# A change to a kernel

A Trainium2 kernel in Tile for eight cores. Each change is traced through the code before it is run; then its result is given, and at the end why.

## The inputs

From the reference program:

~~~python
kernel_name = 'mk_macaron_d1_jaxref_r8_24dc01'
~~~

The reference program's inputs, by name, type and shape, before any split over the cores:

~~~text
L0_attn_x: bfloat16 [4, 512, 128]
L0_attn_Wk: bfloat16 [128, 128]
L0_attn_Wq: bfloat16 [128, 128]
L0_attn_Wv: bfloat16 [128, 128]
L0_attn_Wa: bfloat16 [128, 128]
L0_attn_Wb: bfloat16 [128, 128]
L0_ffn_Wqkv: bfloat16 [6, 128, 3072]
L0_ffn_q_scale: bfloat16 [6, 64]
L0_ffn_k_scale: bfloat16 [6, 64]
L0_ffn_Wo: bfloat16 [6, 1024, 128]
L0_ffn_ln_g: bfloat16 [6, 128]
L0_ffn_ln_b: bfloat16 [6, 128]
L0_ffn_W1: bfloat16 [6, 128, 682]
L0_ffn_b1: bfloat16 [6, 682]
L0_ffn_W2: bfloat16 [6, 341, 128]
L0_ffn_b2: bfloat16 [6, 128]
~~~

## The kernel

This version passes the check below.

~~~python
import numpy as np
import ml_dtypes
import concourse.bass as bass
from concourse import mybir
BF = mybir.dt.bfloat16
F32 = mybir.dt.float32
AF = mybir.ActivationFunctionType
OP = mybir.AluOpType
AX = mybir.AxisListType
BFN = ml_dtypes.bfloat16
DEPTH = 6
NH = 34
MB = 162
EXP_SET = "natural_log_exp_and_others"
GELU_SET = "gelu_and_others"
GROUPS = [list(range(8))]
def input_shard_spec():
    return {"L0_attn_x": (("core_a", "core_b"), None, None)}
def _tables():
    half = np.arange(0, 64, 2, dtype=np.float64)
    inv_freq = 1.0 / 10000.0 ** (half / 64)
    base = (half + 0.4 * 64) / (1.4 * 64)
    def rot(pos, inv, mul):
        m = np.zeros((64, 64))
        th = pos * inv_freq
        sc = base ** (pos / 16.0)
        sc = (1.0 / sc if inv else sc) * mul
        i = np.arange(32)
        m[i, i] = np.cos(th) * sc
        m[i, i + 32] = -np.sin(th) * sc
        m[i + 32, i + 32] = np.cos(th) * sc
        m[i + 32, i] = np.sin(th) * sc
        out = np.zeros((128, 128))
        out[:64, :64] = m.T
        out[64:, 64:] = m.T
        return out
    rope = np.zeros((3, 128, 32, 128))
    for p in range(32):
        rope[0, :, p, :] = rot(p, False, 8.0)
        rope[1, :, p, :] = rot(p, True, 1.0)
        rope[2, :, p, :] = rot(p - 32, True, 1.0)
    t = {"rope": rope.reshape(3, 128, 32 * 128).astype(BFN)}
    NEG = -1e30
    i = np.arange(32)[:, None]
    j = np.arange(32)[None, :]
    prev = np.where(j >= i, 0.0, NEG)
    own = np.where(j <= i, 0.0, NEG)
    ms = np.zeros((2, 128, 64))
    for par in range(2):
        for w in range(4):
            pv = np.full((32, 32), NEG) if (par == 0 and w == 0) else prev
            ms[par, w * 32:(w + 1) * 32, :32] = pv
            ms[par, w * 32:(w + 1) * 32, 32:] = own
    t["pt"] = ms.astype(BFN)
    t["flag"] = np.stack([np.zeros((128, 1)), np.ones((128, 1))]).astype(np.float32)
    sel = np.zeros((128, 8, 32))
    for b in range(8):
        for e in range(2):
            sel[e * 64:(e + 1) * 64, b, 2 * b + e] = 1.0
    selT = np.zeros((128, 2, 8, 128))
    for b in range(8):
        for e in range(2):
            selT[2 * b + e, 0, b, e * 64:(e + 1) * 64] = 1.0
            selT[32 + 2 * b + e, 1, b, e * 64:(e + 1) * 64] = 1.0
    oneh = np.zeros((128, 4, MB))
    for i in range(4):
        oneh[i, i, :] = 1.0
    cen = np.eye(128) - 1.0 / 128
    one = np.full((128, 128), 1.0 / 128)
    t["csta"] = np.concatenate([np.eye(128), cen, one, sel.reshape(128, 256)], axis=1).astype(BFN)
    t["cstb"] = np.concatenate([selT.reshape(128, 2048), oneh.reshape(128, 4 * MB)], axis=1).astype(BFN)
    t["cstf"] = np.concatenate([np.eye(128), cen, one], axis=1).astype(np.float32)
    return t
def kernel(tc, ins, outs):
    nc = tc.nc
    out = outs[0]
    tb = {k: nc.inline_tensor(v, name="tbl_" + k) for k, v in _tables().items()}
    pid = nc.partition_id()
    par = pid % 2
    ACT, DVE, PE = mybir.EngineType.Activation, mybir.EngineType.DVE, mybir.EngineType.PE
    from contextlib import ExitStack
    with ExitStack() as es:
        cp = es.enter_context(tc.tile_pool(name="const", bufs=1))
        wk = es.enter_context(tc.tile_pool(name="work", bufs=2))
        st = es.enter_context(tc.tile_pool(name="state", bufs=2))
        ps = es.enter_context(tc.tile_pool(name="psb", bufs=3, space=bass.MemoryType.PSUM))
        pss = es.enter_context(tc.tile_pool(name="pss", bufs=2, space=bass.MemoryType.PSUM))
        def big():
            return ps.tile([128, 1024], F32, name="big")
        def sm():
            return pss.tile([128, 512], F32, name="sm")
        x_in = ins["L0_attn_x"]
        xr = x_in[0]
        xt = cp.tile([128, 2, 128], BF, name="xt")
        xh = cp.tile([NH, 128], BF, name="xh")
        csta = cp.tile([128, 128 * 3 + 256], BF, name="csta")
        cstb = cp.tile([128, 2048 + 4 * MB], BF, name="cstb")
        cstf = cp.tile([128, 384], F32, name="cstf")
        flag = cp.tile([128, 1], F32, name="flag")
        ptab0 = cp.tile([128, 64], BF, name="ptab0")
        ptab1 = cp.tile([128, 64], BF, name="ptab1")
        wp = es.enter_context(tc.tile_pool(name="wq", bufs=3))
        wq_tiles = []
        def load_wq(k):
            if k < 2 * DEPTH:
                t_ = wp.tile([128, 3072], BF, name="wqkv")
                nc.sync.dma_start(out=t_[:], in_=ins["L0_ffn_Wqkv"][k % DEPTH])
                wq_tiles.append(t_)
        rope = [cp.tile([128, 32, 128], BF, name=f"rope{i}") for i in range(3)]
        w1 = [cp.tile([128, 682], BF, name=f"w1_{l}") for l in range(DEPTH)]
        wo = [cp.tile([128, 8, 128], BF, name=f"wo{l}") for l in range(DEPTH)]
        w2 = [cp.tile([114, 3, 128], BF, name=f"w2_{l}") for l in range(DEPTH)]
        vrow = cp.tile([24, 128], BF, name="vrow")
        btab = cp.tile([128, DEPTH, 2, 128], BF, name="btab")
        b2t = cp.tile([128, DEPTH, 128], BF, name="b2t")
        nc.vector.memset(btab[:], 0.0)
        nc.vector.memset(b2t[:], 0.0)
        nc.sync.dma_start(out=xt[:], in_=xr[bass.ds(par * 256, 256), :].rearrange("(t p) d -> p t d", p=128))
        nc.sync.dma_start(out=xh[:], in_=xr[bass.ds(par * 222, NH), :])
        nc.sync.dma_start(out=csta[:], in_=tb["csta"][:])
        nc.sync.dma_start(out=cstf[:], in_=tb["cstf"][:])
        for i, k in enumerate(["L0_ffn_q_scale", "L0_ffn_k_scale"]):
            for e in range(2):
                nc.gpsimd.dma_start(out=vrow[6 * i:6 * i + 6, e * 64:(e + 1) * 64], in_=ins[k][:, :])
        nc.gpsimd.dma_start(out=vrow[12:18, :], in_=ins["L0_ffn_ln_g"][:, :])
        nc.gpsimd.dma_start(out=vrow[18:24, :], in_=ins["L0_ffn_ln_b"][:, :])
        nc.sync.dma_start(out=flag[:], in_=tb["flag"][bass.ds(par, 1)].rearrange("o p c -> (o p) c"))
        load_wq(0)
        nc.sync.dma_start(out=cstb[:], in_=tb["cstb"][:])
        for i in (1, 2, 0):
            nc.sync.dma_start(out=rope[i][:], in_=tb["rope"][i].rearrange("p (a b) -> p a b", b=128))
        nc.sync.dma_start(out=ptab0[:], in_=tb["pt"][bass.ds(par, 1)].rearrange("o p c -> (o p) c"))
        nc.sync.dma_start(out=ptab1[:], in_=tb["pt"][1])
        for i, r0 in enumerate((0, 114, 227)):
            nc.gpsimd.dma_start(out=btab[i:i + 1, :, :, 0:114], in_=ins["L0_ffn_b1"][:, :].rearrange("l (h f) -> l h f", h=2)[:, :, r0:r0 + 114].unsqueeze(0))
        nc.gpsimd.dma_start(out=b2t[3:4, :, :], in_=ins["L0_ffn_b2"][:, :].unsqueeze(0))
        load_wq(1)
        for l in range(DEPTH):
            nc.sync.dma_start(out=wo[l][:], in_=ins["L0_ffn_Wo"][l].rearrange("(b p) m -> p b m", p=128))
            nc.sync.dma_start(out=w1[l][:], in_=ins["L0_ffn_W1"][l])
            for i, r0 in enumerate((0, 114, 227)):
                nc.sync.dma_start(out=w2[l][:, i, :], in_=ins["L0_ffn_W2"][l][r0:r0 + 114, :])
        wat = {}
        for k in ("Wk", "Wq", "Wv", "Wa", "Wb"):
            wat[k] = cp.tile([128, 128], BF, name="at_" + k)
            nc.sync.dma_start(out=wat[k][:], in_=ins["L0_attn_" + k][:, :])
        ident = csta[:, 0:128]
        cen = csta[:, 128:256]
        onesd = csta[:, 256:384]
        sel = csta[:, 384:640].rearrange("p (b m) -> p b m", b=8)
        selT = cstb[:, 0:2048].rearrange("p (k b m) -> p k b m", k=2, b=8)
        oneh = cstb[:, 2048:2048 + 4 * MB].rearrange("p (l m) -> p l m", l=4)
        identf = cstf[:, 0:128]
        cenf = cstf[:, 128:256]
        onesf = cstf[:, 256:384]
        epsn = cp.tile([128, 1], F32, name="epsn")
        nc.vector.memset(epsn[:], 1e-5)
        lnb8 = cp.tile([128, 1], F32, name="lnb8")
        nc.vector.memset(lnb8[:], float(8.0 * np.log(2.0)))
        rrt = [cp.tile([128, 160], BF, name=f"rr{t}") for t in range(2)]
        sqq1 = cp.tile([128, 8, 160], BF, name="sqq1")
        for t in range(2):
            nc.vector.memset(rrt[t][:], 0.0)
        nc.vector.memset(sqq1[:], 0.0)
        qsf = cp.tile([128, 2, DEPTH], F32, name="qsf")
        qinv = cp.tile([128, 2, DEPTH], F32, name="qinv")
        tmpq = cp.tile([128, 2, DEPTH], F32, name="tmpq")
        selq = cp.tile([128, 2, DEPTH, 8, 32], BF, name="selq")
        lng = cp.tile([128, 2, DEPTH], F32, name="lng")
        lnbz = cp.tile([128, DEPTH, 3, 32], BF, name="lnbz")
        nc.vector.memset(lnbz[:], 0.0)
        def prep_vec():
            vp = pss.tile([128, 1024], BF, name="smt", tag="sm")
            nc.tensor.transpose(vp[:, 0:24], vrow[:], ident[0:24, 0:24])
            nc.vector.tensor_copy(qsf[:].rearrange("p a l -> p (a l)"), vp[:, 0:12])
            nc.vector.tensor_copy(lng[:].rearrange("p a l -> p (a l)"), vp[:, 12:24])
            nc.vector.tensor_tensor(tmpq[:], qsf[:], qsf[:], OP.mult)
            nc.vector.tensor_scalar(tmpq[:], tmpq[:], float(2.0 ** -80), float(2.0 ** -39), OP.is_lt, OP.mult)
            nc.vector.tensor_tensor(qsf[:], qsf[:], tmpq[:], OP.add)
            nc.vector.tensor_tensor(tmpq[:], qsf[:], qsf[:], OP.mult)
            nc.vector.reciprocal(qinv[:], tmpq[:])
        def prep_lnb():
            for i in range(3):
                nc.vector.tensor_copy(lnbz[:, :, i, i], lng[:, 1, :])
        def prep_sel(l):
            for i in range(2):
                nc.vector.tensor_scalar(selq[:, i, l], sel, qinv[:, i, l:l + 1], None, OP.mult)
        def prep_ffn(l):
            bp = sm()
            for h in range(2):
                for i, r0 in enumerate((0, 114, 227)):
                    nc.tensor.matmul(bp[0:32, h * 128:h * 128 + 114], lnbz[:, l, i, :], w1[l][:, h * 341 + r0:h * 341 + r0 + 114], start=(i == 0), stop=(i == 2))
            bv = btab[0:3, l, :, 0:114]
            nc.vector.tensor_tensor(bv, bv, bp[0:3, 0:256].rearrange("p (h f) -> p h f", h=2)[:, :, 0:114], OP.add)
            nc.vector.tensor_scalar(w1[l][:], w1[l][:], lng[:, 0, l:l + 1], None, OP.mult)
            nc.vector.memset(w2[l][0:1, 2, :], 0.0)
        XF = cp.tile([128, 290], F32, name="XF")
        def load_x():
            tp = pss.tile([128, 1024], BF, name="smt", tag="sm")
            nc.tensor.transpose(tp[:, 0:NH], xh[:], ident[0:NH, 0:NH])
            nc.tensor.transpose(tp[:, NH:NH + 128], xt[:, 0, :], ident)
            nc.tensor.transpose(tp[:, NH + 128:NH + 256], xt[:, 1, :], ident)
            nc.vector.tensor_copy(XF[:], tp[:, 0:290])
        def rstd_of(var_ps, n, tag):
            pool = cp if tag == "m" else wk
            lv = pool.tile([128, n], F32, name="lv" + tag, tag="lv" + tag)
            nc.scalar.activation(lv[:], var_ps, AF.Ln, bias=epsn[:])
            rs = pool.tile([128, n], F32, name="rs" + tag, tag="rs" + tag)
            nc.scalar.activation(rs[:], lv[:], AF.Exp, scale=-0.5)
            return rs
        def ln_fm(dst, src, n):
            xc = sm()
            nc.tensor.matmul(xc[:, 0:n], cenf, src, start=True, stop=True)
            sq = cp.tile([128, n], F32, name="lnsq", tag="lnsq")
            nc.scalar.activation(sq[:], xc[:, 0:n], AF.Square)
            vp = sm()
            nc.tensor.matmul(vp[:, 0:n], onesf, sq[:], start=True, stop=True)
            rs = rstd_of(vp[:, 0:n], n, "m")
            nc.vector.tensor_tensor(dst, xc[:, 0:n], rs[:], OP.mult)
        class Tile_:
            def __init__(self, t, l, X, Xm, Xn, sh):
                self.t, self.l, self.X, self.Xm, self.Xn, self.sh = t, l, X, Xm, Xn, sh
                self.w = wq_tiles[sh["k"]]
                self.nk = 160 if t else 128
                self.k0 = 128 * t
                self.ko = 32 if t else 0
            def K(self):
                xs, rawk, w, l = self.sh["xs"], self.sh["rawk"], self.w, self.l
                pk = big()
                c0 = self.k0 + self.ko
                for b in range(8):
                    nc.tensor.matmul(pk[:, b * 128:(b + 1) * 128], w[:, 1024 + b * 128:1024 + (b + 1) * 128], xs[:, c0:c0 + 128], start=True, stop=True)
                if self.t:
                    ph = sm()
                    for b in range(8):
                        nc.tensor.matmul(ph[:, b * 32:(b + 1) * 32], w[:, 1024 + b * 128:1024 + (b + 1) * 128], xs[:, 128:160], start=True, stop=True)
                nc.scalar.activation(rawk[:, :, c0:c0 + 128], pk[:].rearrange("p (b c) -> p b c", b=8), AF.Identity, scale=qsf[:, 1, l:l + 1])
                if self.t:
                    nc.vector.tensor_scalar(rawk[:, :, 128:160], ph[:, 0:256].rearrange("p (b c) -> p b c", b=8), qsf[:, 1, l:l + 1], None, OP.mult)
            def SK(self):
                rawk, sqk, l, nk = self.sh["rawk"], self.sh["sqk"], self.l, self.nk
                a, e = self.k0, self.k0 + nk
                nc.vector.tensor_tensor(sqk[:, :, a:e], rawk[:, :, a:e], rawk[:, :, a:e], OP.mult)
            def NK(self):
                rawk, sqk, l, nk = self.sh["rawk"], self.sh["sqk"], self.l, self.nk
                a, e = self.k0, self.k0 + nk
                self.n2 = sm()
                for b in range(8):
                    nc.tensor.matmul(self.n2[32:64, 0:nk], selq[:, 1, l, b, :], sqk[:, b, a:e], start=(b == 0), stop=(b == 7))
            def Q(self):
                xs, w, l = self.sh["xs"], self.w, self.l
                m0 = 32 + 128 * self.t
                p = big()
                for b in range(8):
                    nc.tensor.matmul(p[:, b * 128:(b + 1) * 128], w[:, b * 128:(b + 1) * 128], xs[:, m0:m0 + 128], start=True, stop=True)
                self.rawq = wk.tile([128, 8, 128], BF, name="rawq")
                nc.scalar.activation(self.rawq[:].rearrange("p b c -> p (b c)"), p[:], AF.Identity, scale=qsf[:, 0, l:l + 1])
            def SQ(self):
                l, nk, rawq = self.l, self.nk, self.rawq
                if self.t:
                    sqq = sqq1
                    nc.vector.tensor_tensor(sqq1[:, :, 32:160], rawq[:], rawq[:], OP.mult)
                else:
                    sqq = wk.tile([128, 8, 128], BF, name="sqq0", bufs=1)
                    nc.vector.tensor_tensor(sqq[:], rawq[:], rawq[:], OP.mult)
                self.sqq = sqq
            def NQ(self):
                l, nk, sqq = self.l, self.nk, self.sqq
                for b in range(8):
                    nc.tensor.matmul(self.n2[0:32, 0:nk], selq[:, 0, l, b, :], sqq[:, b, :], start=(b == 0), stop=(b == 7))
                self.nf = wk.tile([64, 160], F32, name="nf")
                nc.vector.tensor_scalar(self.nf[:, 0:nk], self.n2[0:64, 0:nk], 1e-24, None, OP.max)
            def NR(self):
                nk = self.nk
                lnn = wk.tile([64, 160], F32, name="lnn")
                nc.scalar.activation(lnn[:, 0:nk], self.nf[:, 0:nk], AF.Ln, scale=65536.0)
                nc.scalar.activation(rrt[self.t][0:64, 0:nk], lnn[:, 0:nk], AF.Exp, bias=lnb8[0:64], scale=-0.5)
            def V(self, hh):
                if hh == 0:
                    self.v2 = wk.tile([128, 4, 512], BF, name="v2")
                xs, w = self.sh["xs"], self.w
                p = big()
                for wl in (2 * hh, 2 * hh + 1):
                    g = 4 * self.t + wl
                    for e in range(2):
                        wv = w[:, 2048:3072].rearrange("p (b f) -> p b f", f=128)[:, :, e * 64:(e + 1) * 64]
                        nc.tensor.matmul(p[e * 64:(e + 1) * 64, (wl % 2) * 512:(wl % 2) * 512 + 512], xs[:, g * 32:g * 32 + 64], wv, start=True, stop=True)
                nc.scalar.activation(self.v2[:, 2 * hh:2 * hh + 2, :], p[:].rearrange("p (a b) -> p a b", a=2), AF.Copy)
            def V0(self):
                self.V(0)
            def V1(self):
                self.V(1)
            def HK(self):
                rawk, rr = self.sh["rawk"], rrt[self.t]
                c0 = self.k0 + self.ko
                if self.t:
                    ph = sm()
                    for b in range(8):
                        nc.tensor.matmul(ph[:, b * 32:(b + 1) * 32], selT[:, 1, b, :], rr[:, 0:32], start=True, stop=True)
                    rh = rawk[:, :, 128:160]
                    nc.vector.tensor_tensor(rh, rh, ph[:, 0:256].rearrange("p (b c) -> p b c", b=8), OP.mult)
                p = big()
                for b in range(8):
                    nc.tensor.matmul(p[:, b * 128:(b + 1) * 128], selT[:, 1, b, :], rr[:, self.ko:self.ko + 128], start=True, stop=True)
                rk = rawk[:, :, c0:c0 + 128]
                nc.vector.tensor_tensor(rk, rk, p[:].rearrange("p (b c) -> p b c", b=8), OP.mult)
            def HQ(self):
                p = big()
                for b in range(8):
                    nc.tensor.matmul(p[:, b * 128:(b + 1) * 128], selT[:, 0, b, :], rrt[self.t][:, self.ko:self.ko + 128], start=True, stop=True)
                rq = self.rawq[:].rearrange("p b c -> p (b c)")
                nc.vector.tensor_tensor(rq, rq, p[:], OP.mult)
            def rope_(self, ri, srcv, dst, on_act):
                p = big()
                for i in range(32):
                    nc.tensor.matmul(p[:, i * 32:(i + 1) * 32], rope[ri][:, i, :], srcv[:, :, :, i], start=True, stop=True)
                src = p[:].rearrange("p (i c) -> p c i", i=32)
                if on_act:
                    nc.scalar.activation(dst, src, AF.Copy)
                else:
                    nc.vector.tensor_copy(dst, src)
            def RP(self):
                self.kk = wk.tile([128, 8, 4, 64], BF, name="kk")
                g0 = 4 * self.t
                rw = self.sh["rawk"][:].rearrange("p b (w i) -> p b w i", i=32)
                self.rope_(2, rw[:, :, g0:g0 + 4, :], self.kk[:].rearrange("p b w j -> p (b w) j")[:, :, 0:32], True)
            def RO(self):
                g0 = 4 * self.t
                rw = self.sh["rawk"][:].rearrange("p b (w i) -> p b w i", i=32)
                self.rope_(1, rw[:, :, g0 + 1:g0 + 5, :], self.kk[:].rearrange("p b w j -> p (b w) j")[:, :, 32:64], True)
            def RQ(self):
                self.qq = wk.tile([128, 8, 4, 32], BF, name="qq")
                self.rope_(0, self.rawq[:].rearrange("p b (w i) -> p b w i", i=32), self.qq[:].rearrange("p b w i -> p (b w) i"), True)
            def scores(self, last):
                mS = ptab1 if self.t else ptab0
                S = big()
                for e in range(2):
                    nc.tensor.matmul(S[:, e * 512:(e + 1) * 512].rearrange("p (b j) -> p b j", j=64), ident, mS[:].unsqueeze(1).to_broadcast([128, 8, 64]), start=True, stop=False)
                for b in range(8):
                    for wl in range(4):
                        for e in range(2):
                            r0 = e * 64
                            oc = e * 512 + b * 64
                            nc.tensor.matmul(S[wl * 32:wl * 32 + 32, oc:oc + 64], self.qq[r0:r0 + 64, b, wl, :], self.kk[r0:r0 + 64, b, wl, :], start=False, stop=(last and b == 7))
                return S
            def S1(self):
                S = self.scores(True)
                self.nmax = wk.tile([128, 16], BF, name="nmax")
                nc.vector.tensor_reduce(self.nmax[:], S[:].rearrange("p (h j) -> p h j", j=64), AX.X, OP.max, negate=True)
            def S2(self):
                self.S = self.scores(False)
            def EX(self):
                S = self.S
                for e in range(2):
                    nc.tensor.matmul(S[:, e * 512:(e + 1) * 512].rearrange("p (b j) -> p b j", j=64), ident, self.nmax[:, e * 8:(e + 1) * 8].unsqueeze(2).to_broadcast([128, 8, 64]), start=False, stop=True)
                self.P = wk.tile([128, 2, 64, 8], BF, name="P")
                nc.scalar.activation(self.P[:].rearrange("p e j b -> p e b j"), S[:].rearrange("p (e b j) -> p e b j", e=2, j=64), AF.Exp)
            def SM(self):
                P = self.P
                den = wk.tile([128, 16], F32, name="den")
                rden = wk.tile([128, 16], BF, name="rden")
                nc.vector.tensor_reduce(den[:].rearrange("p (e b) -> p e b", e=2), P[:].rearrange("p e j b -> p e b j"), AX.X, OP.add)
                with nc.allow_low_precision("softmax row factor"):
                    nc.vector.reciprocal(rden[:], den[:])
                nc.vector.tensor_tensor(P[:], P[:], rden[:].rearrange("p (e b) -> p e b", e=2).unsqueeze(2).to_broadcast([128, 2, 64, 8]), OP.mult)
            def TR(self):
                pb = pss.tile([128, 8, 128], BF, name="smt", tag="sm")
                for b in range(8):
                    nc.tensor.transpose(pb[:, b, :], self.P[:].rearrange("p e j b -> p b (e j)")[:, b], ident)
                self.PT = wk.tile([128, 8, 128], BF, name="PT")
                nc.vector.tensor_copy(self.PT[:], pb[:])
            def O(self):
                O = big()
                Ov = O[:].rearrange("p (b c) -> p b c", b=8)
                for wl in range(4):
                    for b in range(8):
                        for e in range(2):
                            r0 = e * 64
                            nc.tensor.matmul(Ov[r0:r0 + 64, b, wl * 32:wl * 32 + 32], self.v2[r0:r0 + 64, wl, b * 64:(b + 1) * 64], self.PT[r0:r0 + 64, b, wl * 32:wl * 32 + 32], start=True, stop=True)
                self.Os = wk.tile([128, 8, 128], BF, name="Os")
                nc.scalar.activation(self.Os[:], Ov, AF.Copy)
            def W(self):
                wop = sm()
                for b in range(8):
                    nc.tensor.matmul(wop[:, 0:128], wo[self.l][:, b, :], self.Os[:, b, :], start=(b == 0), stop=(b == 7))
                a0 = NH + 128 * self.t
                nc.vector.tensor_tensor(self.Xm[:, a0:a0 + 128], self.X[:, a0:a0 + 128], wop[:, 0:128], OP.add)
            def XC(self):
                every = st.tile([128, 8, NH], F32, name="every")
                with tc.collective(replica_groups=GROUPS, shared_outs=[every[:]], sems=1) as cc:
                    (recv,) = cc.sems
                    inc = cc.remote_dma_broadcast_einops(every[:], self.Xm[:, 256:290], remote_sem=recv, repeat="R p f -> S p R f")
                    cc.wait_inc(recv, inc, acquire=[every[:]])
                self.sh["every"] = every
            def LA(self):
                t, Xm = self.t, self.Xm
                T, m = (129, 127) if t else (-33, MB)
                if t == 0:
                    nc.vector.tensor_scalar(Xm[:, 0:NH], self.sh["every"][:, bass.ds((pid // 2) * 2, 1), :].rearrange("p o f -> p (o f)"), flag[:], None, OP.mult)
                xs2 = wk.tile([128, m], BF, name=f"xs2{t}", bufs=1)
                nc.vector.tensor_copy(xs2[0:64, :], Xm[0:64, T + NH:T + NH + m])
                nc.scalar.activation(xs2[64:128, :], Xm[64:128, T + NH - 1:T + NH - 1 + m], AF.Copy)
                xc = sm()
                nc.tensor.matmul(xc[:, 0:m], cen, xs2[:], start=True, stop=True)
                lsq = wk.tile([128, m], BF, name=f"lsq{t}", bufs=1)
                nc.scalar.activation(lsq[:], xc[:, 0:m], AF.Square)
                self.lsq, self.xc = lsq, xc
            def LV(self):
                t, lsq = self.t, self.lsq
                m = 127 if t else MB
                vp = sm()
                if t == 0:
                    warm(vp[:], 1)
                nc.tensor.matmul(vp[:, 0:m], onesd, lsq[:], start=True, stop=True)
                self.rs = rstd_of(vp[:, 0:m], m, f"t{t}")
            def LB(self):
                t, rs, xc = self.t, self.rs, self.xc
                m = 127 if t else MB
                self.xn = wk.tile([128, m], BF, name=f"xn{t}", bufs=1)
                nc.vector.tensor_tensor(self.xn[:], xc[:, 0:m], rs[:], OP.mult)
            def GB(self):
                t, l = self.t, self.l
                m = 127 if t else MB
                self.hp = hp = big()
                for half in (1, 0):
                    nc.tensor.matmul(hp[0:114, half * 512:half * 512 + 3 * m].rearrange("p (i m) -> p i m", i=3), btab[:, l, half, 0:114], oneh[:, 0:3, 0:m], start=True, stop=False)
            def GW(self):
                t, l, hp = self.t, self.l, self.hp
                m = 127 if t else MB
                for half in (1, 0):
                    for i in range(3):
                        f0 = (0, 114, 227)[i] + 341 * half
                        nc.tensor.matmul(hp[0:114, half * 512 + i * m: half * 512 + (i + 1) * m], w1[l][:, f0:f0 + 114], self.xn[:], start=False, stop=(i == 2))
            def GG(self):
                t, l, hp = self.t, self.l, self.hp
                m = 127 if t else MB
                gl = wk.tile([114, 3 * m], BF, name=f"gl{t}", bufs=1)
                nc.scalar.activation(gl[:], hp[0:114, 512:512 + 3 * m], AF.Gelu)
                self.hh = wk.tile([114, 3, m], BF, name=f"hh{t}", bufs=1)
                nc.vector.tensor_tensor(self.hh[:].rearrange("p a b -> p (a b)"), hp[0:114, 0:3 * m], gl[:], OP.mult)
            def Y(self, nwarm):
                t, l = self.t, self.l
                m = 127 if t else MB
                self.yp = yp = sm()
                warm(yp[:], nwarm)
                nc.tensor.matmul(yp[:, 0:m], b2t[:, l, :], oneh[:, 3, 0:m], start=True, stop=False)
                for i in range(3):
                    nc.tensor.matmul(yp[:, 0:m], w2[l][:, i, :], self.hh[:, i, :], start=False, stop=(i == 2))
            def YA(self):
                Xm, Xn, yp = self.Xm, self.Xn, self.yp
                if self.t == 0:
                    nc.vector.tensor_tensor(Xn[:, NH:NH + 129], Xm[:, NH:NH + 129], yp[:, 33:162], OP.add)
                else:
                    nc.vector.tensor_tensor(Xn[:, 163:290], Xm[:, 163:290], yp[:, 0:127], OP.add)
            def YH(self):
                nc.vector.scalar_tensor_tensor(self.Xn[:, 1:NH], self.yp[:, 0:33], flag[:], self.Xm[:, 1:NH], OP.mult, OP.add)
        def warm(dst, n):
            for _ in range(n):
                nc.tensor.matmul(dst, ident, cstb[:, 0:512], start=True, stop=True)
        def warm_sm(n):
            p = sm()
            warm(p[:], n)
        ORDER = ("K1 Q1 SK1 K0 SQ1 SK0 Q0 NK1 NQ1 NR1 NK0 V01 SQ0 HK1 V11 NQ0 NR0 HQ1 RP1 RO1 HK0 RQ1 S11 S21 V00 HQ0 EX1 "
                 "RP0 RO0 SM1 RQ0 TR1 V10 S10 S20 EX0 O1 SM0 W1 XC1 TR0 O0 LA1 W0 LV1").split()
        def run_pass(X, base):
            def mk_xs(X):
                xs = st.tile([128, 288], BF, name="xs")
                nc.vector.tensor_copy(xs[0:64, 128:288], X[0:64, 130:290])
                nc.scalar.activation(xs[64:128, 128:288], X[64:128, 129:289], AF.Copy)
                return xs
            def mk_xs2(xs, X):
                nc.vector.tensor_copy(xs[0:64, 0:128], X[0:64, 2:130])
                nc.vector.tensor_copy(xs[64:128, 0:128], X[64:128, 1:129])
            xs = mk_xs(X)
            for l in range(DEPTH):
                load_wq(base + l + 2)
                Xm = st.tile([128, 290], F32, name="Xm")
                Xn = st.tile([128, 290], F32, name="Xn")
                sh = {"k": base + l, "xs": xs, "rawk": st.tile([128, 8, 288], BF, name="rawk"), "sqk": st.tile([128, 8, 288], BF, name="sqk", bufs=1)}
                if base == 0:
                    prep_sel(l)
                T = [Tile_(t, l, X, Xm, Xn, sh) for t in range(2)]
                for n_, s_ in enumerate(ORDER):
                    getattr(T[int(s_[-1])], s_[:-1])()
                    if n_ == 0:
                        mk_xs2(xs, X)
                if base == 0:
                    if l == 0:
                        prep_lnb()
                    prep_ffn(l)
                T[0].LA()
                T[1].LB()
                T[1].GB()
                T[0].LV()
                T[1].GW()
                nc.scalar.preload_act_table_set(GELU_SET)
                T[0].LB()
                T[0].GB()
                warm_sm(1)
                T[0].GW()
                T[1].GG()
                T[0].GG()
                nc.scalar.preload_act_table_set(EXP_SET)
                T[1].Y(4)
                T[0].Y(1)
                T[1].YA()
                T[0].YA()
                warm_sm(1)
                X = Xn
                if l < DEPTH - 1:
                    xs = mk_xs(X)
                T[0].YH()
            return X
        nc.scalar.preload_act_table_set(EXP_SET)
        with tc.manual_schedule(engines={ACT, DVE, PE}):
            X0 = cp.tile([128, 290], F32, name="X0")
            load_x()
            ln_fm(X0[:], XF[:], 290)
            prep_vec()
            nc.vector.tensor_scalar(X0[:, 0:NH], X0[:, 0:NH], flag[:], None, OP.mult)
            Y = run_pass(X0, 0)
            X1 = cp.tile([128, 256], F32, name="X1")
            nc.vector.scalar_tensor_tensor(X1[:], Y[:, NH:290], 0.5, XF[:, NH:290], OP.mult, OP.add)
            XA = cp.tile([128, 8, 256], F32, name="XA", tag="ga")
            with tc.collective(replica_groups=GROUPS, shared_outs=[XA[:]], sems=1) as cc:
                (recv,) = cc.sems
                inc = cc.remote_dma_broadcast_einops(XA[:], X1[:], remote_sem=recv, repeat="R p f -> S p R f")
                cc.wait_inc(recv, inc, acquire=[XA[:]])
            XX = cp.tile([128, 512], F32, name="XX")
            nc.vector.tensor_copy(XX[:, 0:256], X1[:])
            nc.vector.tensor_copy(XX[:, 256:512], XA[:, bass.ds((pid // 2) * 2 + (1 - par), 1), :].rearrange("p o f -> p (o f)"))
            LF = cp.tile([128, 512], F32, name="LF")
            ln_fm(LF[:], XX[:], 512)
            LB = cp.tile([128, 512], BF, name="LB")
            nc.vector.tensor_copy(LB[:], LF[:])
            wf = {}
            for k in ("Wk", "Wq", "Wv", "Wa", "Wb"):
                wf[k] = cp.tile([128, 128], F32, name="atf_" + k)
                nc.vector.tensor_copy(wf[k][:], wat[k][:])
            p = sm()
            nc.tensor.matmul(p[:, 0:128], wf["Wa"][:], wf["Wq"][:], start=True, stop=True)
            t1 = cp.tile([128, 128], F32, name="t1")
            nc.vector.tensor_copy(t1[:], p[:, 0:128])
            p = sm()
            nc.tensor.matmul(p[:, 0:128], wf["Wk"][:], t1[:], start=True, stop=True)
            G = cp.tile([128, 128], F32, name="G")
            nc.vector.tensor_copy(G[:], p[:, 0:128])
            p = sm()
            nc.tensor.transpose(p[:, 0:128], wf["Wb"][:], identf)
            wbT = cp.tile([128, 128], F32, name="wbT")
            nc.vector.tensor_copy(wbT[:], p[:, 0:128])
            p = sm()
            nc.tensor.matmul(p[:, 0:128], wf["Wv"][:], wbT[:], start=True, stop=True)
            Hm = cp.tile([128, 128], BF, name="Hm")
            nc.vector.tensor_copy(Hm[:], p[:, 0:128])
            p = sm()
            nc.tensor.matmul(p[:], G[:], LF[:], start=True, stop=True)
            Z = cp.tile([128, 512], F32, name="Z")
            nc.vector.tensor_copy(Z[:], p[:])
            p = sm()
            for kt in range(4):
                nc.tensor.matmul(p[:, kt * 128:(kt + 1) * 128], LB[:, kt * 128:(kt + 1) * 128], Hm[:], start=True, stop=True)
            U = cp.tile([128, 512], BF, name="U")
            nc.scalar.activation(U[:], p[:], AF.Copy)
            X2 = cp.tile([128, 290], F32, name="X2")
            for (c0, nq, xo) in ((0, 128, NH), (128, 128, NH + 128), (478, NH, 0)):
                e = sm()
                nc.tensor.matmul(e[0:nq, :], LF[:, c0:c0 + nq], Z[:], start=True, stop=True)
                mx = wk.tile([128, 1], F32, name="mx")
                nc.vector.tensor_reduce(mx[0:nq], e[0:nq, :], AX.X, OP.max, negate=True)
                Pm = wk.tile([128, 512], BF, name="Pm")
                sm_ = wk.tile([128, 1], F32, name="sm_")
                nc.scalar.activation(Pm[0:nq, :], e[0:nq, :], AF.Exp, bias=mx[0:nq], accum_out=sm_[0:nq])
                rc = wk.tile([128, 1], F32, name="rc")
                nc.vector.reciprocal(rc[0:nq], sm_[0:nq])
                Pn = wk.tile([128, 512], BF, name="Pn")
                nc.vector.tensor_scalar(Pn[0:nq, :], Pm[0:nq, :], rc[0:nq], None, OP.mult)
                tpp = pss.tile([128, 1024], BF, name="smt", tag="sm")
                for kt in range(4):
                    nc.tensor.transpose(tpp[:, kt * nq:(kt + 1) * nq], Pn[0:nq, kt * 128:(kt + 1) * 128], ident[0:nq, 0:nq])
                Pt = wk.tile([128, 4, 128], BF, name="Pt")
                nc.vector.tensor_copy(Pt[:, :, 0:nq], tpp[:, 0:4 * nq].rearrange("p (a b) -> p a b", a=4))
                av = sm()
                for kt in range(4):
                    nc.tensor.matmul(av[:, 0:nq], U[:, kt * 128:(kt + 1) * 128], Pt[:, kt, 0:nq], start=(kt == 0), stop=(kt == 3))
                nc.vector.tensor_tensor(X2[:, xo:xo + nq], XX[:, c0:c0 + nq], av[:, 0:nq], OP.add)
            X3 = cp.tile([128, 290], F32, name="X3")
            ln_fm(X3[:], X2[:], 290)
            nc.vector.tensor_scalar(X3[:, 0:NH], X3[:, 0:NH], flag[:], None, OP.mult)
            Y2 = run_pass(X3, DEPTH)
            X4 = cp.tile([128, 256], F32, name="X4")
            nc.vector.scalar_tensor_tensor(X4[:], Y2[:, NH:290], 0.5, X2[:, NH:290], OP.mult, OP.add)
            p = sm()
            nc.tensor.transpose(p[:, 0:128], X4[:, 0:128], identf)
            nc.tensor.transpose(p[:, 128:256], X4[:, 128:256], identf)
            mine = cp.tile([128, 256], BF, name="mine")
            nc.vector.tensor_copy(mine[:], p[:, 0:256])
            allo = cp.tile([128, 8, 256], BF, name="allo", tag="ga")
            with tc.collective(replica_groups=GROUPS, shared_outs=[allo[:]], sems=1) as cc:
                (recv,) = cc.sems
                inc = cc.remote_dma_broadcast_einops(allo[:], mine[:], remote_sem=recv, repeat="R p f -> S p R f")
                cc.wait_inc(recv, inc, acquire=[allo[:]])
            for r in range(4):
                ov = out[r].rearrange("(c t p) d -> p c t d", c=2, t=2)
                nc.sync.dma_start(out=ov, in_=allo[:, 2 * r:2 * r + 2, :].rearrange("p c (t d) -> p c t d", t=2))
~~~

## The check

Each version is built for the chip and then run in the instruction-level simulator with its race detector on. The run must end, and the outputs must be finite and agree with the reference within bounds. A version can fail by a data race, a semaphore race, a deadlock, NaN or inf, wrong values, a read of memory that it has not written, or a refusal by the build. The simulator fills memory that was never written with NaN and refuses most reads of bytes that still belong to an earlier tile. Tile gives a tile its slot at its first write; tiles of one tag take their slots in the order in which the code first writes them, while other ready work may be reordered; a deadlock over slots is found when the kernel is built.

## Change 1, to the kernel above

~~~diff
--- before.py
+++ after.py
@@ -219,6 +219,7 @@
             nc.vector.tensor_tensor(dst, xc[:, 0:n], rs[:], OP.mult)
         class Tile_:
             def __init__(self, t, l, X, Xm, Xn, sh):
+                self.hp, self.Ob = None, None
                 self.t, self.l, self.X, self.Xm, self.Xn, self.sh = t, l, X, Xm, Xn, sh
                 self.w = wq_tiles[sh["k"]]
                 self.nk = 160 if t else 128
@@ -275,21 +276,32 @@
                 lnn = wk.tile([64, 160], F32, name="lnn")
                 nc.scalar.activation(lnn[:, 0:nk], self.nf[:, 0:nk], AF.Ln, scale=65536.0)
                 nc.scalar.activation(rrt[self.t][0:64, 0:nk], lnn[:, 0:nk], AF.Exp, bias=lnb8[0:64], scale=-0.5)
-            def V(self, hh):
+            def VM(self, hh):
                 if hh == 0:
                     self.v2 = wk.tile([128, 4, 512], BF, name="v2")
+                    self.vp = {}
                 xs, w = self.sh["xs"], self.w
-                p = big()
+                p = self.vp[hh] = big()
                 for wl in (2 * hh, 2 * hh + 1):
                     g = 4 * self.t + wl
                     for e in range(2):
                         wv = w[:, 2048:3072].rearrange("p (b f) -> p b f", f=128)[:, :, e * 64:(e + 1) * 64]
                         nc.tensor.matmul(p[e * 64:(e + 1) * 64, (wl % 2) * 512:(wl % 2) * 512 + 512], xs[:, g * 32:g * 32 + 64], wv, start=True, stop=True)
-                nc.scalar.activation(self.v2[:, 2 * hh:2 * hh + 2, :], p[:].rearrange("p (a b) -> p a b", a=2), AF.Copy)
-            def V0(self):
-                self.V(0)
-            def V1(self):
-                self.V(1)
+            def VE(self, hh):
+                nc.scalar.activation(self.v2[:, 2 * hh:2 * hh + 2, :], self.vp[hh][:].rearrange("p (a b) -> p a b", a=2), AF.Copy)
+            def PF(self):
+                if self.sh["k"] < DEPTH:
+                    if self.l == 0:
+                        prep_lnb()
+                    prep_ffn(self.l)
+            def OW(self, n):
+                if self.Ob is None:
+                    self.Ob = big()
+                warm(self.Ob[:, 0:512], n)
+            def GA(self):
+                self.hp = big()
+            def GX(self, n):
+                warm(self.hp[:, 0:512], n)
             def HK(self):
                 rawk, rr = self.sh["rawk"], rrt[self.t]
                 c0 = self.k0 + self.ko
@@ -370,7 +382,7 @@
                 self.PT = wk.tile([128, 8, 128], BF, name="PT")
                 nc.vector.tensor_copy(self.PT[:], pb[:])
             def O(self):
-                O = big()
+                O = self.Ob if self.Ob is not None else big()
                 Ov = O[:].rearrange("p (b c) -> p b c", b=8)
                 for wl in range(4):
                     for b in range(8):
@@ -408,11 +420,9 @@
             def LV(self):
                 t, lsq = self.t, self.lsq
                 m = 127 if t else MB
-                vp = sm()
-                if t == 0:
-                    warm(vp[:], 1)
-                nc.tensor.matmul(vp[:, 0:m], onesd, lsq[:], start=True, stop=True)
-                self.rs = rstd_of(vp[:, 0:m], m, f"t{t}")
+                vp = self.xc[:, 256:256 + m]
+                nc.tensor.matmul(vp, onesd, lsq[:], start=True, stop=True)
+                self.rs = rstd_of(vp, m, f"t{t}")
             def LB(self):
                 t, rs, xc = self.t, self.rs, self.xc
                 m = 127 if t else MB
@@ -421,7 +431,7 @@
             def GB(self):
                 t, l = self.t, self.l
                 m = 127 if t else MB
-                self.hp = hp = big()
+                hp = self.hp = self.hp if self.hp is not None else big()
                 for half in (1, 0):
                     nc.tensor.matmul(hp[0:114, half * 512:half * 512 + 3 * m].rearrange("p (i m) -> p i m", i=3), btab[:, l, half, 0:114], oneh[:, 0:3, 0:m], start=True, stop=False)
             def GW(self):
@@ -460,8 +470,13 @@
         def warm_sm(n):
             p = sm()
             warm(p[:], n)
-        ORDER = ("K1 Q1 SK1 K0 SQ1 SK0 Q0 NK1 NQ1 NR1 NK0 V01 SQ0 HK1 V11 NQ0 NR0 HQ1 RP1 RO1 HK0 RQ1 S11 S21 V00 HQ0 EX1 "
-                 "RP0 RO0 SM1 RQ0 TR1 V10 S10 S20 EX0 O1 SM0 W1 XC1 TR0 O0 LA1 W0 LV1").split()
+        ORDER = ("K1 Q1 SK1 K0 SQ1 SK0 Q0 NK1 VM01 NQ1 VM11 NR1 VE01 VE11 NK0 SQ0 HK1 NQ0 HQ1 NR0 RP1 HK0 RO1 RQ1 VM00 VE00 "
+                 "S11 S21 HQ0 EX1 RP0 PF0 RO0 SM1 RQ0 TR1 VM10 VE10 S10 S20 EX0 O1 OW20 SM0 W1 XC1 TR0 OW20 O0 GA1 GX31 W0 LA1").split()
+        def vsplit(s_):
+            name, t = s_[:-1], int(s_[-1])
+            if name[-1].isdigit() and name[0] in "VOG":
+                return name[:-1], t, (int(name[-1]),)
+            return name, t, ()
         def run_pass(X, base):
             def mk_xs(X):
                 xs = st.tile([128, 288], BF, name="xs")
@@ -481,17 +496,17 @@
                     prep_sel(l)
                 T = [Tile_(t, l, X, Xm, Xn, sh) for t in range(2)]
                 for n_, s_ in enumerate(ORDER):
-                    getattr(T[int(s_[-1])], s_[:-1])()
+                    nm_, t_, ar_ = vsplit(s_)
+                    getattr(T[t_], nm_)(*ar_)
                     if n_ == 0:
                         mk_xs2(xs, X)
-                if base == 0:
-                    if l == 0:
-                        prep_lnb()
-                    prep_ffn(l)
                 T[0].LA()
+                T[1].GB()
+                T[1].LV()
+                T[0].GA()
+                T[0].GX(1)
+                T[0].LV()
                 T[1].LB()
-                T[1].GB()
-                T[0].LV()
                 T[1].GW()
                 nc.scalar.preload_act_table_set(GELU_SET)
                 T[0].LB()
~~~

### Trace

1. The diff, hunk by hunk.
 - `__init__` sets `self.hp, self.Ob = None, None`.
 - `V` splits into `VM` (PE, tag big) and `VE` (ACT into `v2`). `PF`, `OW`, `GA` and `GX` are new.
 - `O` may take `self.Ob`.
 - `LV` loses its own `sm()` and its warm matmul, and writes `self.xc[:, 256:256 + m]`.
 - `GB` may take an existing `hp`.
 - `ORDER` is rewritten and `vsplit` parses it.
 - `run_pass` drops its prep block and reorders its tail.
 No SBUF tile, semaphore or pool is added.

2. Does the parser send each token to a real method? `VM01` gives name `VM0`, t=1, hence `VM(0)`. `VE11` gives `VE(1)`, `OW20` gives `OW(2)` on T0, and `GX31` gives `GX(3)` on T1. `GA1`, `PF0` and `O1` have no digit left in the name. `S11` keeps `S1` because S is not in "VOG". Every name exists.

3. Are `vp`, `v2`, `hp` and `Ob` set before use? For T1, `VM01` creates `v2` and the dict, then come `VM11 VE01 VE11`. For T0, `VM00 VE00` precede `VM10 VE10`. The dict `self.vp` is not the local `vp` of `LV`. The tile objects are rebuilt each layer by `T = [Tile_(...)...]`, so no old `hp` survives. Names are settled.

4. Big slots: three slots of 4 KiB, two banks each. PE, ACT and DVE follow code order. First writes are K1=A, Q1=B, K0=C, Q0=A (K1's ACT read precedes), VM01=B (after Q1's ACT), VM11=C (after K0's ACT), HK1=A (after Q0's ACT). Could the two V tiles held at once block NQ1? NQ1 uses an sm tile, and VM11's slot needs only K0's ACT, which sits before NR1. ACT then runs NR1, VE01, VE11. NR1 needs the `nf` made from NQ1, whose PE work waits on nothing later.

5. Middle of the layer: HQ1=B (after VE01), RP1=C (after VE11), HK0=A (after HK1's DVE multiply), RO1=B (after HQ1's multiply), RQ1=C (after RP1's ACT), VM00=A (after HK0's multiply), S11=B, S21=C, HQ0=A (after VE00), RP0=B (after the `nmax` reduce), RO0=C (after EX1's exp), RQ0=A, VM10=B, S10=C, S20=A. HK0 reads `rrt[0]`; NR0 stands before RP1 on ACT, and RP1's copy does not stand in its way. Each release comes from an instruction whose own inputs are earlier in all three orders.

6. End of the layer: O1=B (after VE10), Ob=C (after S10's reduce, before SM0 on DVE), hp1=A (after EX0's exp), hp0=B (after O1's `Os` copy). The next layer's K1 takes C after O0's copy, Q1 takes A after T1's `GG`, and K0 takes B after T0's `GG`. In layer 5 and pass two the sequence repeats. No cycle over big.

7. Sm slots: two banks. K1's `ph`=0, NK1's `n2`=1, NK0's `n2`=0, HK1's `ph`=1 once `n2` of T1 has been read; NQ0 then completes slot 0. PF0's `bp`=0, TR1=1, W1=0, TR0=1, W0=0, xc1=1, xc0=0. The old vp tiles would have needed a third slot here; now `vp = self.xc[:, 256:256 + m]`. `warm_sm(1)` comes after both `LB` calls, so it takes slot 1, yp1 takes 0, yp0 takes 1, and the last warm takes 0 after `T[1].YA()`. `T[0].YH()` still owns slot 1. In pass two PF takes none and the parity shifts, with the same lifetimes. No cycle.

8. Is sharing the xc bank safe? The end column is 256+162=418, below 512, and `xc` holds 0:162, so columns do not overlap. The LV matmul has start=True. The Trainium skill's PSUM page says that clears has_written over the bank and leaves data in place. The xc group was a single start/stop matmul and nothing accumulates on it later, so its data stays good. Collision: LV needs `lsq`, the output of the Square that is the only earlier reader of xc. The `Ln` reads vp after that matmul. `LB` on DVE reads xc but also needs `rs`, made from the Ln. The three engines are chained by data.

9. Does `GX` damage `GB`? The warm fills `hp[:, 0:512]` with start=True, stop=True. `GB` follows with start=True over 114 partitions, four quadrants, columns 0:486 or 0:381. That overwrites and sets the bits that `GW` accumulates on with start=False. Half 1 is the other bank. T1 runs GX in ORDER before `T[1].GB()`, and T0 runs `T[0].GX(1)` before `T[0].GB()`. All are TensorE writes, which the skill says land in issue order. `GG` reads only rewritten columns.

10. Does `OW` damage `O0`? It writes `Ob[:, 0:512]` twice with two matmuls. `O` writes each block with start=True: two 64-partition halves, 8 blocks, 4 windows of 32, covering all 128 x 1024. Nothing reads warm values. Could a full-array warm and O's 64-row tiles collide in the bank? The skill warns of different row tiles running at once; the full-array matmul occupies every row group, so it does not run beside a 64-row one. `ident` then q·k in `scores` has that same form. Closed by the occupied row groups.

11. `PF0` runs earlier. It needs `lng` (from `prep_vec` before `run_pass`), `lnbz` (at l==0 `prep_lnb` runs first), and `w1`, `btab`, `w2` loads issued in the preamble. `sh["k"] < DEPTH` is true exactly for base 0. Readers `GB`, `GW` and `Y` all come later, and the scaling of `w1[l]` follows the bias matmuls that read it raw. Each layer is prepared once.

12. Data order of other moved steps. RO0 reads rawk columns 32:160, of which 128:160 come from HK1, well before. LA1 reads Xm columns 162:290, all from W1. XC1 sends 256:290 after W1. `T[0].LA()` follows W0 and `cc.wait_inc`. VM01 reads xs 128:224, from `mk_xs`; VM00 reads xs from 0, filled by `mk_xs2` after K1.

13. Activation tables: both `LV` calls (Ln, Exp) now precede `preload_act_table_set(GELU_SET)`, and both `GG` calls stay between the two preloads. VE and O copies are in the exp phase.

14. New operands: warm destinations are 512 fp32, one bank; lsq and onesd are bf16 with fp32 output; VE reads PSUM on ACT and writes bf16 to SBUF. `v2` has two slots, first written by VE01 then VE00, freed by O1 and O0.

15. Weighing: no wait cycle, stale read or lost accumulation was met. The riskiest new access is the LV matmul into a live xc bank, closed by `nc.tensor.matmul(vp, onesd, lsq[:], start=True, stop=True)` waiting on lsq and by LB waiting on rs. The forecast is that the version passes.

Verdict before the run: it passes the check (chance of passing: 90 in 100).

### Result

The version passed the check.

## Why change 1 passed

A near version deadlocked:

~~~text
concourse.bass_interp.DeadlockException: Deadlock detected!
Tile wqkv_2209 (needed by I-2210, InstDMACopy from kernel.py::107) is waiting for a slot of tag 'wqkv' (without tag= or offset=, a tile's tag is its name) of pool 'wq' (bufs=3); all of that tag's slots are held by wqkv_1241, wqkv_176, wqkv_269.
Tile sm_1174 (needed by I-1175, InstMatmult from kernel.py::426) is waiting for a slot of tag 'sm' (without tag= or offset=, a tile's tag is its name) of pool 'pss' (bufs=2); all of that tag's slots are held by sm_1160, sm_1168.
If the tiles on a line above must be live at the same time, raise bufs= for their tag or give some of them another tag.
[cut]
~~~

From that version to this one:

~~~diff
--- before.py
+++ after.py
@@ -421,9 +421,7 @@
                 t, lsq = self.t, self.lsq
                 m = 127 if t else MB
-                vp = sm()
-                if t == 0:
-                    warm(vp[:], 1)
-                nc.tensor.matmul(vp[:, 0:m], onesd, lsq[:], start=True, stop=True)
-                self.rs = rstd_of(vp[:, 0:m], m, f"t{t}")
+                vp = self.xc[:, 256:256 + m]
+                nc.tensor.matmul(vp, onesd, lsq[:], start=True, stop=True)
+                self.rs = rstd_of(vp, m, f"t{t}")
             def LB(self):
                 t, rs, xc = self.t, self.rs, self.xc
@@ -506,4 +504,6 @@
                 T[1].GB()
                 T[1].LV()
+                T[0].GA()
+                T[0].GX(1)
                 T[0].LV()
                 T[1].LB()
~~~

The place most likely to break was the `sm` tag: pool `pss` has `bufs=2`, and at the layer's tail both slots hold live `xc` tiles. `T[0].LA()` runs before `T[1].LV()`, and each `xc` is read last by its own `LB`, which needs `rs` made from `vp`.

In the near version `LV` began with `vp = sm()`, a third tile. Its slot could come only from an `LB`: T1's waits on that `vp`, and T0's waits on T0's `vp`, which the code first writes after it. The message says `sm_1174`, needed by a matmul, waits while `sm_1160` and `sm_1168` hold the slots. Line 426 is the matmul in `LV` itself (the hunk starts at 421), and T0's `vp` would be first written by `warm`, so the waiting tile is T1's `vp`; the holders are the two `xc` tiles, the last `sm` tiles written before it. The `wqkv` line is likely a consequence: a later weight load waits for layers that never run.

The passing version writes `vp = self.xc[:, 256:256 + m]`. No new tile is needed, and the columns (256 to at most 418) miss `xc`'s 0:162 inside a 512-column bank. The PSUM skill page says a starting matmul clears bits, not data, so `xc` survives for `LB`.

The original kernel also had `vp = sm()`, but `LV1` stood in `ORDER` before `T[0].LA()`, and `T[1].LB()` ran before `T[0].LV()`, so two slots sufficed.

Deciding rule: a tile waits until one of its tag's slots is released (message and code).

The trace in hindsight. Step 7 decided it: "The old vp tiles would have needed a third slot here" is what the near run reports. Step 8 closes the sharing of the bank through `lsq` and `rs`.

Step 7 has one loose aside: "In pass two PF takes none and the parity shifts". That holds for the tiles after `PF` within a layer, but it passes over the shift from layer to layer. With `PF` a layer takes 15 `sm` tiles, so the parity of the tile count alternates between layers of pass one. Without it a layer takes 14, so the parity of the tile count stays fixed in pass two. The lifetimes, and so the result, are unaffected.

Step 10's row-group argument is partly inference from the tiling pages; the simulator's pass does not settle it for a chip. The result settles the slot-cycle doubts of steps 4 to 7 for the build.

To carry over. When a reorder brings two producers ahead of either's consumer, count the live tiles of the tag against `bufs` at the next first write. Where a tile reuses spare columns of a live PSUM bank, check that the columns are disjoint, that no accumulation continues there and that data dependencies order the engines.
